# A change to a kernel

A Trainium2 kernel in raw Bass. Each change is traced through the code before it is run; then its result is given, and at the end why.

## The inputs

From the reference program:

~~~python
kernel_name = 'mk_adj_preln_d4_adj_r2_9f3f6d'
~~~

The reference program's inputs, by name, type and shape:

~~~text
x: float32 [8, 1024, 64]
adj: float32 [1024, 1024]
L0_gnn_H: float32 [1024, 64]
L0_gnn_W: float32 [64, 64]
L0_gnn_W_ind: float32 [64, 64]
L0_gnn_a_node: float32 [64]
L0_gnn_a_gn: float32 [64]
L0_gnn_a_ge: float32 [64]
L0_gnn_fcW: float32 [64, 128]
L0_gnn_fcb: float32 [128]
L0_gnn_av: float32 [128]
L1_gnn_W: float32 [64, 64]
L1_gnn_a: float32 [128]
L2_gnn_net_params: float32 [8192]
L3_gnn_Wh: float32 [8, 64, 128]
L3_gnn_bh: float32 [8, 128]
L3_gnn_W_out: float32 [1024, 64]
L3_gnn_b_out: float32 [64]
~~~

## The kernel

This version passes the check below. Parts that the changes do not touch are left out, as marked.

~~~python
from contextlib import ExitStack, contextmanager
import concourse.bass as bass
from concourse import mybir
ALU = mybir.AluOpType
ACT = mybir.ActivationFunctionType
F32 = mybir.dt.float32
F32R = mybir.dt.float32r
BF16 = mybir.dt.bfloat16
AX = mybir.AxisListType.X
P = 128
B, N, F = 8, 1024, 64
NT = N // P
HALF = N // 2
QUARTER = N // 4
HEADS, HID = 8, 128
# ... lines 16 to 20 left out
    def __init__(self, eng, sem, base=0):
        self.eng, self.sem, self.base, self.n = eng, sem, base, 0
# ... lines 23 to 28 left out
    before = nc.snapshot_sems()
# ... lines 30 to 34 left out
def layer_norm(nc, m, name, g):
    with ExitStack() as ctx:
# ... lines 37 to 50 left out
        loaded = nc.alloc_semaphore(name + "_loaded")
# ... lines 52 to 57 left out
        def _(sp):
            sp.wait_ge(cleared, len(g.clear))
            for place, src in g.loads:
                sp.dma_start(place, src).then_inc(loaded, 16)
            sp.wait_ge(loaded, 16 * len(g.loads))
        @block.vector
        def _(dve):
            link = Chain(dve, step)
            for q in range(parts):
                r = slice(q * rp, (q + 1) * rp)
                link(dve.tensor_reduce(mean[:, r], x[:, r, :], AX, ALU.add))
                link(dve.tensor_scalar(mean[:, r], mean[:, r], 1.0 / F, None, ALU.mult))
                dve.tensor_tensor(h[:, r, :], x[:, r, :],
                                  mean[:, r].unsqueeze(2).to_broadcast([P, rp, F]),
                                  ALU.subtract).then_inc(centred, 1)
            for q in range(parts):
                r = slice(q * rp, (q + 1) * rp)
                dve.wait_ge(squared, q + 1)
                ins = dve.tensor_reduce(var[:, r], sq[:, r, :], AX, ALU.add)
                link(ins)
            dve.tensor_scalar(var[:], var[:], 1.0 / F, EPS, ALU.mult, ALU.add).then_inc(var_ready, 1)
# ... lines 79 to 81 left out
            dve.scalar_tensor_tensor(out=h, in0=h, scalar=0.0,
                                     in1=var[:].unsqueeze(2).to_broadcast([P, rows, F]),
                                     op0=ALU.max, op1=ALU.mult)
        @block.scalar
        def _(act):
            for q in range(parts):
                r = slice(q * rp, (q + 1) * rp)
# ... lines 89 to 92 left out
def attention_pipeline(nc, m, ctx, name, vector_tiles):
    a = Mem()
    a.vector_tiles = vector_tiles
    def sb(n, shape, dt=F32):
        return ctx.enter_context(nc.sbuf_tensor(f"{name}_{n}", shape, dt))
    def sem(n):
        return nc.alloc_semaphore(f"{name}_{n}")
# ... lines 100 to 104 left out
    a.row_inv = sb("row_inv", [P, 2, NT])
    a.inv_cols = sb("inv_cols", [P, HALF])
    a.z = sb("z", [P, 2, HALF])
# ... lines 108 to 113 left out
    a.inv_ready = sem("inv_ready")
    a.inv_turned = sem("inv_turned")
    a.inv_copied = sem("inv_copied")
    a.z_ready = sem("z_ready")
    a.z_normed = sem("z_normed")
    return a
def pe_turn(pe, m, a, g, t, first):
    pe.wait_ge(a.exp_ready, g * NT + t + 1)
    for half in range(2):
        if not (first and t == 0):
            pe.wait_ge(a.copied[half], g * NT + t)
        for k in range(4):
            j = half * 4 + k
            ins = pe.transpose(m.ps_turn[:, half, k * P:(k + 1) * P],
                               a.weights[:, t % 3, j * P:(j + 1) * P], m.ident[:])
        ins.then_inc(a.turned[half], 1)
def pe_inverse_rows(pe, m, a, g, par):
    pe.wait_ge(a.inv_ready, g + 1)
    for t in range(NT):
        side, col = t // 2 % 2, t // 4 * QUARTER + t % 2 * P
        ins = pe.matmul(m.ps_misc[side * F:(side + 1) * F, 1, col:col + P],
                        a.row_inv[:, par, t:t + 1].to_broadcast([P, F]), m.ident[:],
                        start=True, stop=True)
    ins.then_inc(a.inv_turned, 1)
def pe_values(pe, m, a, g, half, js, values):
# ... lines 139 to 141 left out
    for j in js:
        for side in range(2):
            i = half * HALF + side * QUARTER
# ... lines 145 to 147 left out
    if half == 1 and js[-1] == NT - 1:
        ins.then_inc(a.z_ready, 1)
# ... lines 150 to 153 left out
def dve_mask(dve, m, a, g, par, t, scores, mask, first, alone=False):
# ... lines 155 to 159 left out
    dve.tensor_tensor_reduce(a.masked[:, t % 2, :], scores, mask, -1.0, HUGE, ALU.add, ALU.min,
# ... lines 161 to 167 left out
def dve_inverse(dve, m, a, g, par):
    dve.wait_ge(a.exp_ready, g * NT + NT)
    dve.reciprocal(a.row_inv[:, par, :], a.row_sum[:, par, :]).then_inc(a.inv_ready, 1)
def dve_normalise(dve, m, a, g, par):
    dve.wait_ge(a.z_ready, g + 1)
    dve.wait_ge(a.inv_copied, g + 1)
    dve.tensor_tensor(a.z[:, par, :], m.ps_misc[:, 0, :], a.inv_cols[:], ALU.mult)\
       .then_inc(a.z_normed, 1)
def act_exp(act, m, a, g, par, t, first):
# ... lines 177 to 179 left out
    act.activation(a.weights[:, t % 3, :], a.masked[:, t % 2, :], ACT.Exp, scale=-1.0,
# ... lines 181 to 193 left out
def split(nc, ctx, name, shape):
    return (ctx.enter_context(nc.sbuf_tensor(name + "_hi", shape, F32R)),
            ctx.enter_context(nc.sbuf_tensor(name + "_lo", shape, F32R)))
def empty_rows(nc, m):
    with ExitStack() as ctx:
# ... lines 199 to 212 left out
        def _(dve):
# ... lines 214 to 220 left out
            dve.tensor_scalar(sign[:], top[:], 0.0, -1.0, ALU.is_gt, ALU.mult).then_inc(found, 1)
            dve.wait_ge(found, 2)
            dve.wait_ge(counted, 1)
            dve.scalar_tensor_tensor(out=m.row_scale[:], in0=m.ps_score[:, 0, 0:NT * B]
                                     .rearrange("p (t b) -> p t b", b=B), scalar=0.0,
                                     in1=sign[:], op0=ALU.is_gt, op1=ALU.mult)
            dve.wait_ge(turned, 1)
            dve.tensor_scalar(m.marks[:], m.ps_score[:, 1, :], ZERO_COL, None, ALU.mult)
        @block.tensor
        def _(pe):
# ... lines 231 to 237 left out
            for t in range(NT):
                ins = pe.matmul(m.ps_score[:, 1, t * P:(t + 1) * P], zero[:, t, :], m.ident[:],
                                start=True, stop=True)
            ins.then_inc(turned, 1)
def last_attention(nc, m, w, d, x_saved):
    name = "hid"
    HEAD_UNITS = B * HEADS
    UNITS = HEAD_UNITS + B
    TILES = UNITS * NT
    Q = 32
    NB = N // Q
    RING = 4
    with ExitStack() as ctx:
        def sb(n, shape, dt=F32):
            return ctx.enter_context(nc.sbuf_tensor(f"{name}_{n}", shape, dt))
        def sem(n):
            return nc.alloc_semaphore(f"{name}_{n}")
# ... lines 255 to 263 left out
        row_inv = sb("row_inv", [P, 2, NT])
        inv_cols = sb("inv_cols", [P, P, NT])
        z = sb("z", [P, N])
        hidden = sb("hidden", [P, N])
        share = sb("share", [P, HALF])
        inv_rows = nc.dram_tensor("hid_inv_rows", (2, P, NT), F32).ap()
        row_space = nc.dram_tensor("hid_row_space", (2 * B, N, F), F32).ap()
        mark_rows = nc.dram_tensor("hid_mark_rows", (B, N), F32).ap()
        masks = sb("masks", [P, 2, N], BF16)
        x_in = wz[:].rearrange("p h d -> p (h d)").rearrange("p (k t f) -> p k t f", k=2, f=F)
        col_mask = sb("col_mask", [P, 2, N], BF16)
        col_flag = sb("col_flag", [P, B, NT], BF16)
# ... lines 276 to 283 stand in the diff
        gram_split = sem("gram_split")
        x_copied = sem("x_copied")
        rows_loaded = sem("rows_loaded")
        out_rows_loaded = sem("out_rows_loaded")
        weights_loaded = sem("weights_loaded")
        rows_saved = sem("rows_saved")
# ... lines 290 to 305 left out
        z_ready = sem("z_ready")
        z_normed = sem("z_normed")
        inv_ready = sem("inv_ready")
# ... lines 309 to 311 left out
        hidden_read = sem("hidden_read")
        hidden_done = sem("hidden_done")
        out_ready = sem("out_ready")
        out_taken = sem("out_taken")
        out_added = sem("out_added")
        rows_turned = sem("rows_turned")
        rows_back = sem("rows_back")
        flag_step = sem("flag_step")
        flags_ready = sem("flags_ready")
# ... lines 321 to 329 stand in the diff
        stored = sem("stored")
        def wide(lo):
            return m.ps_low[:, lo:lo + 2, :].rearrange("p a n -> p (a n)")
        def y_banks(g):
            return 0 if g == 0 else 2
        def prep_bank(n, k):
            return k if n == 0 else 1
        def batch_of(g):
            return g // HEADS if g < HEAD_UNITS else g - HEAD_UNITS
        def turn_back(p):
            if p % HEADS == 2 and HEADS < p < HEAD_UNITS + HEADS:
                return p // HEADS - 1
            return None
# ... lines 343 to 360 stand in the diff
                             allow_slow_non_contiguous=True).then_inc(col_stored, 16)
            def spread_flags(b):
# ... lines 363 to 368 stand in the diff
            def load_x(b):
                if b >= 2:
                    sp.wait_ge(stored, 16 * (b - 1))
                else:
                    sp.wait_ge(hidden_ready, HEAD_UNITS)
                sp.dma_start(x_in[:, b % 2, :, :],
                             x_saved.rearrange("p (t b f) -> p t b f", b=B, f=F)[:, :, b, :])\
                    .then_inc(x_in_loaded, 16)
            def store(b):
                sp.wait_ge(final_ready, b + 1)
                sp.dma_start(d["out"][:, :, b, :], x_in[:, b % 2, :, :]).then_inc(stored, 16)
            def load_marks(b):
                sp.dma_start(m.marks[:], mark_rows[b].rearrange("(a n) -> a n", a=1).to_broadcast([P, N]))\
                  .then_inc(marks_loaded, 16)
            sp.dma_start(mark_rows, m.marks[0:B, :]).then_inc(marks_stored, 16)
            for place, src in w.loads:
                sp.dma_start(place, src).then_inc(weights_loaded, 16)
# ... lines 386 to 395 stand in the diff
                    if g:
                        sp.wait_ge(z_normed, g)
                    sp.dma_start(inv_cols[:].rearrange("p i t -> p (i t)"),
                                 inv_rows[g % 2].rearrange("(a p) t -> a (p t)", a=1).to_broadcast([P, N]))\
                        .then_inc(inv_spread, 16)
                if g % HEADS == HEADS - 3 and g // HEADS + 1 < B:
                    sp.wait_ge(y_split, g + 3)
                    load_marks(g // HEADS + 1)
# ... lines 404 to 420 stand in the diff
                if HEAD_UNITS <= g < UNITS:
                    load_x(g - HEAD_UNITS)
                if HEAD_UNITS - 3 <= g < UNITS - 3:
                    spread_flags(g - HEAD_UNITS + 3)
            sp.wait_ge(stored, 16 * B)
        @block.tensor
        def _(pe):
            def turn_rows(n, part, bank):
                for k in range(4):
                    t = 4 * part + k
                    for c in range(2):
                        ins = pe.matmul(m.ps_low[c * F:(c + 1) * F, bank, k * P:(k + 1) * P],
                                        m.h[:, t, n, :], m.ident[:], start=True, stop=True)
                return ins
            def rows_of_out(b):
                pe.wait_ge(out_added, (HEADS - 1) * (b + 1))
                for t in range(NT):
                    c, k = t // 2, t % 2
                    ins = pe.matmul(m.ps_low[k * F:(k + 1) * F, 1, c * P:(c + 1) * P], m.h[:, t, b, :],
                                    m.ident[:], start=True, stop=True)
                ins.then_inc(rows_turned, 1)
            def project(g):
                if g >= HEAD_UNITS:
                    pe.wait_ge(rows_back, g - HEAD_UNITS + 1)
# ... lines 445 to 448 left out
                for half in range(2):
                    for k in range(2):
                        ins = pe.matmul(m.ps_low[:, y_banks(g) + half, :], gram[k][:, g % HEADS, :],
                                        xs[:, g // HEADS % 2, half * HALF:(half + 1) * HALF],
                                        start=(k == 0), stop=(k == 1))
                ins.then_inc(y_ready, 1)
            def score(i):
# ... lines 456 to 462 left out
                for half in range(2):
                    for k in range(2):
                        ins = pe.matmul(m.ps_score[:, i % 2, half * HALF:(half + 1) * HALF],
                                        xs[:, batch_of(g) % 2, t * P:(t + 1) * P],
                                        y[g % 2][k][:, half * HALF:(half + 1) * HALF],
                                        start=(k == 0), stop=(k == 1))
                ins.then_inc(scores_ready, 1)
            def values(g, part):
                if part == 0:
                    if g >= HEAD_UNITS:
                        pe.wait_ge(out_rows_loaded, 16 * P // Q * (g - HEAD_UNITS + 1))
                    elif g % HEADS == 0:
                        pe.wait_ge(rows_loaded, 16 * P // Q * (g // HEADS + 1))
                    pe.wait_ge(tile_turned, (g + 1) * NT)
                    if g:
                        pe.wait_ge(hidden_read, g)
                    if g + 2 < UNITS:
                        pe.wait_ge(y_copied, g + 3)
                for b in range(part * NB // 4, (part + 1) * NB // 4):
                    c = b % 2
                    for a in range(P // Q):
                        ins = pe.matmul(m.ps_low[c * F:(c + 1) * F, a, 0:NT * Q],
                                        x_rep[a * Q:(a + 1) * Q, batch_of(g) % 2, b, :],
                                        weights_t[a * Q:(a + 1) * Q, g % 2, b, :, :],
# ... lines 487 to 489 left out
            def head_out(g):
                pe.wait_ge(z_normed, g + 1)
                if g:
                    pe.wait_ge(out_taken, g)
                for half in range(2):
                    ins = pe.matmul(m.ps_low[:, half, :], wz[:, g % HEADS, :],
# ... lines 496 to 509 stand in the diff
                pe.wait_ge(z_ready, g + 2)
                for half in range(2):
                    ins = pe.matmul(m.ps_low[half * F:(half + 1) * F, 0, :], wo[:, g % HEADS, :],
                                    hidden[:, half * HALF:(half + 1) * HALF],
                                    start=True, stop=True)
                ins.then_inc(out_ready, 1)
# ... lines 516 to 519 left out
            for h in range(HEADS):
# ... lines 521 to 523 left out
                pe.matmul(m.ps_low[:, h % 2, 0:P], w2, w2, start=True, stop=True).then_inc(gram_ready, 1)
# ... lines 525 to 529 left out
            for g in range(UNITS + 2):
                n, u = g // HEADS + 1, g % HEADS
                for t in range(NT):
                    if g * NT + t + 2 < TILES:
                        score(g * NT + t + 2)
                    if t == 0:
                        if n < B and u in (4, 5):
                            pe.wait_ge(x_split, 2 * n + u - 3)
                        if g and turn_back(g - 1) is not None:
                            pe.wait_ge(rows_back, turn_back(g - 1) + 1)
# ... lines 540 to 543 left out
                    if 2 <= t < 6 and 1 <= g <= UNITS:
                        values(g - 1, t - 2)
                    if t == 6 and n < B and u in (3, 4):
                        pe.wait_ge(z_ready, g)
                        turn_rows(n, u - 3, prep_bank(n, u - 3)).then_inc(x_turned, 1)
                    if t == 6 and turn_back(g) is not None:
                        pe.wait_ge(z_ready, g)
                        rows_of_out(turn_back(g))
                    if t == 6 and 2 <= g < HEAD_UNITS + 2:
                        project_out(g - 2)
                    if t == 7 and g + 2 < UNITS:
                        if g:
                            pe.wait_ge(z_ready, g)
# ... lines 557 to 560 left out
        def _(dve):
            def split_rows(n, part):
                dve.wait_ge(x_hi_ready, 2 * n + part + 1)
                cols = slice(part * HALF, (part + 1) * HALF)
                dve.tensor_tensor(xs[F:P, n % 2, cols], m.ps_low[F:P, prep_bank(n, part), :],
                                  xs[F:P, n % 2, cols], ALU.subtract).then_inc(x_split, 1)
            def find_largest(b):
                dve.wait_ge(rows_back, b + 1)
                dve.tensor_reduce(largest[:, b, :], m.h[:, :, b, :], AX, ALU.max, apply_absolute_value=True)\
                   .then_inc(flag_step, 1)
            def build_mask(i):
                b, t = i // NT - HEAD_UNITS, i % NT
                if t == 0:
                    dve.wait_ge(col_spread, 16 * (b + 1))
# ... lines 575 to 578 left out
            def mask_tile(i):
# ... lines 580 to 583 left out
                if g < HEAD_UNITS:
                    mask, scale = m.mask[:, t, :], m.row_scale[:, t, g // HEADS:g // HEADS + 1]
                else:
                    b = g - HEAD_UNITS
                    dve.wait_ge(mask_built, b * NT + t + 1)
                    mask, scale = masks[:, t % 2, :], row_flag[:, b, t:t + 1]
                dve.tensor_tensor_reduce(ring[:, i % RING, :], m.ps_score[:, i % 2, :], mask, scale, HUGE,
                                         ALU.add, ALU.min,
                                         neg_max[:, g % 2, t:t + 1]).then_inc(masked_ready, 1)
            def turn_tile(i):
                g, t = i // NT, i % NT
                dve.wait_ge(exp_ready, i + 1)
                if t == 0 and g >= 2:
                    dve.wait_ge(values_ready, g - 1)
                dve.transpose(weights_t[:, g % 2, :, t, :],
                              ring[:, i % RING, :].rearrange("p (b j) -> p b j", j=Q)).then_inc(tile_turned, 1)
            def leaky(g):
                dve.wait_ge(hidden_read, g + 1)
# ... lines 602 to 610 stand in the diff
                dve.wait_ge(gram_hi, h + 1)
                dve.tensor_tensor(gram[1][:, h, :], m.ps_low[:, h % 2, 0:P], gram[0][:, h, :],
                                  ALU.subtract).then_inc(gram_split, 1)
            dve.wait_ge(x_copied, 16)
            mask_tile(0)
            mask_tile(1)
            for g in range(UNITS + 2):
                n, u = g // HEADS + 1, g % HEADS
                for t in range(NT):
# ... lines 620 to 626 left out
                    if t == 1 and 1 <= g <= UNITS:
# ... lines 628 to 630 left out
                    if t == 1 and g and turn_back(g - 1) is not None:
                        find_largest(turn_back(g - 1))
# ... lines 633 to 635 left out
        def _(act):
            def round_rows(n, part):
                act.wait_ge(x_turned, 2 * n + part + 1)
                act.copy(xs[:, n % 2, part * HALF:(part + 1) * HALF],
                         m.ps_low[:, prep_bank(n, part), :]).then_inc(x_hi_ready, 1)
            def round_y(g):
# ... lines 642 to 645 left out
                if g >= HEAD_UNITS:
                    act.copy(xs[0:F, g % 2, :], m.ps_low[0:F, 2:4, :].rearrange("p a n -> p (a n)"))
# ... lines 648 to 654 left out
            def exp_tile(i):
                g, t = i // NT, i % NT
                act.wait_ge(masked_ready, i + 1)
                act.activation(ring[:, i % RING, :], ring[:, i % RING, :], ACT.Exp, scale=-1.0,
                               bias=neg_max[:, g % 2, t:t + 1],
                               accum_out=row_sum[:, g % 2, t:t + 1]).then_inc(exp_ready, 1)
            def copy_z(g):
# ... lines 662 to 664 left out
                act.copy(z[:].rearrange("p (t a j) -> p a t j", t=NT, a=P // Q),
                         m.ps_low[:, :, 0:NT * Q].rearrange("p a (t j) -> p a t j", j=Q)).then_inc(z_ready, 1)
            def activate(g):
                act.wait_ge(hidden_ready, g + 1)
                if g:
                    act.wait_ge(out_ready, g)
                act.activation(hidden[:], wide(0), ACT.Identity, bias=bias[:, g % HEADS:g % HEADS + 1])\
                   .then_inc(hidden_read, 1)
            def final_activate(g):
                b = g - HEAD_UNITS
                act.wait_ge(hidden_ready, g + 1)
                act.wait_ge(out_ready, HEAD_UNITS)
# ... lines 677 to 684 stand in the diff
                if adds > 0:
                    act.wait_ge(out_added, adds)
                if g % HEADS == 0:
                    act.copy(m.h[:, :, g // HEADS, :], m.ps_low[:, 0, :].rearrange("p (t f) -> p t f", f=F))\
                        .then_inc(out_taken, 1)
                else:
                    act.copy(share[:], m.ps_low[:, 0, :]).then_inc(out_taken, 1)
            def take_rows(b):
                act.wait_ge(rows_turned, b + 1)
                act.copy(m.h[:, :, b, :].rearrange("p (h c) f -> p h c f", h=2),
                         m.ps_low[:, 1, :].rearrange("p (c h f) -> p h c f", h=2, f=F)).then_inc(rows_back, 1)
            round_rows(0, 0)
            round_rows(0, 1)
            for h in range(HEADS):
                act.wait_ge(gram_ready, h + 1)
                act.copy(gram[0][:, h, :], m.ps_low[:, h % 2, 0:P]).then_inc(gram_hi, 1)
# ... lines 701 to 703 left out
            for g in range(UNITS + 2):
                n, u = g // HEADS + 1, g % HEADS
                for t in range(NT):
                    if g < UNITS:
                        exp_tile(g * NT + t)
                    if t == 0 and g + 1 < UNITS:
# ... lines 710 to 714 left out
                    if t == 3 and HEAD_UNITS <= g + 1 < UNITS:
                        copy_lo(g + 1)
                    if t == 6 and 1 <= g <= UNITS:
# ... lines 718 to 720 left out
                    if t == 6 and turn_back(g) is not None:
                        take_rows(turn_back(g))
                    if t == 6 and n < B and u in (3, 4):
                        round_rows(n, u - 3)
                    if t == 7 and g + 2 < UNITS:
                        round_y(g + 2)
        @block.gpsimd
        def _(pool):
            def split_y(g):
                pool.wait_ge(y_copied, g + 1)
                pool.wait_ge(y_hi, g + 1)
                if g >= HEAD_UNITS:
                    pool.tensor_tensor(y[g % 2][1][:], y_wide[:], y[g % 2][0][:], ALU.subtract)\
# ... lines 734 to 737 left out
                pool.tensor_tensor(y_wide[:], y_wide[:], y[g % 2][0][:], ALU.subtract).then_inc(y_lo, 1)
                pool.wait_ge(y_lo, g + 1)
                pool.tensor_tensor(y[g % 2][1][:], y_wide[:], m.marks[:], ALU.add).then_inc(y_split, 1)
            def normalise(g):
                pool.wait_ge(z_ready, g + 1)
                pool.wait_ge(inv_spread, 16 * (g + 1))
                rows = z[:].rearrange("p (t i) -> p t i", t=NT)
                pool.tensor_tensor(rows, rows, inv_cols[:].rearrange("p i t -> p t i"), ALU.mult)\
                    .then_inc(z_normed, 1)
            def add_out(g):
                if g % HEADS == 0:
                    return
                adds = g - g // HEADS - 1
                pool.wait_ge(out_taken, g + 1)
                if adds > 0:
                    pool.wait_ge(out_added, adds)
# ... lines 754 to 768 stand in the diff
                    .then_inc(flags_ready, 1)
                pool.tensor_scalar(row_flag[:, b, :], largest[:, b, :], 0.0, -1.0, ALU.is_gt, ALU.mult)\
                    .then_inc(flags_ready, 1)
            def add_x(g):
                b = g - HEAD_UNITS
                link = Chain(pool, final_step, b)
                pool.wait_ge(hidden_read, g + 1)
                pool.wait_ge(x_in_loaded, 16 * (b + 1))
# ... lines 777 to 794 stand in the diff
def project(nc, m, ctx, name, weight, width, dests):
    turned = ctx.enter_context(nc.sbuf_tensor(name + "_turned", [P, B // 2, N], F32))
    ready = nc.alloc_semaphore(name + "_ready")
    copied = nc.alloc_semaphore(name + "_copied")
    done = nc.alloc_semaphore(name + "_done")
    taken = [nc.alloc_semaphore(f"{name}_taken{i}") for i in range(2)]
    with ExitStack() as inner:
# ... lines 802 to 804 left out
        def _(pe):
            for q in range(B // 2):
                if q >= 2:
                    pe.wait_ge(copied, q - 1)
                for t in range(NT):
                    ins = pe.transpose(m.ps_score[:, q % 2, t * P:(t + 1) * P],
                                       m.h[:, t, 2 * q:2 * q + 2, :].rearrange("p a f -> p (a f)"),
                                       m.ident[:])
# ... lines 813 to 842 left out
def mix(nc, m, ctx, name, values, finish, act_finish=None):
# ... lines 844 to 848 left out
    with ExitStack() as inner:
# ... lines 850 to 869 left out
        def _(dve):
            for t in range(NT):
                dve.wait_ge(rounded, t + 1)
                dve.tensor_tensor(lo[:, t, :], values(t), hi[:, t, :], ALU.subtract).then_inc(parted, 1)
# ... lines 874 to 876 left out
class Weights:
    def __init__(self, nc, ctx, name):
        self.nc, self.ctx, self.name, self.clear, self.loads = nc, ctx, name, [], []
    def buffer(self, n, shape):
        return self.ctx.enter_context(self.nc.sbuf_tensor(f"{self.name}_{n}", shape, F32))
# ... lines 882 to 935 left out
def graph_layer(nc, m, g):
    with ExitStack() as ctx:
        for r in range(2):
            with ExitStack() as part:
# ... lines 940 to 942 left out
                def finish(dve, t, ps):
# ... lines 944 to 947 left out
                    return dve.scalar_tensor_tensor(out=x, in0=ps, scalar=0.0, in1=x,
                                                    op0=ALU.max, op1=ALU.add)
                mix(nc, m, part, f"gl{r}_m", lambda t: zw[:, t, :, :].rearrange("p b f -> p (b f)"), finish)
def graph_attention_layer(nc, m, g):
    name = "gat"
    with ExitStack() as ctx:
        def sb(n, shape, dt=F32):
            return ctx.enter_context(nc.sbuf_tensor(f"{name}_{n}", shape, dt))
        def sem(n):
            return nc.alloc_semaphore(f"{name}_{n}")
# ... lines 958 to 961 left out
        with ExitStack() as prep:
# ... lines 963 to 966 left out
            def _(pe):
                rows = w_rows[:].rearrange("o a f -> o (a f)")
                pe.matmul(m.ps_misc[:, 0, 0:P], rows, a_cols[:, 1:2].to_broadcast([F, P]),
# ... lines 970 to 973 left out
            def _(dve):
# ... lines 975 to 977 left out
                for k in range(2):
                    half = slice(k * F, (k + 1) * F)
# ... lines 980 to 987 left out
        z_exp = sb("z_exp", [P, HALF])
# ... lines 989 to 998 left out
        def _(pe):
            def spread_e2(u):
                for half in range(2):
                    ins = pe.matmul(m.ps_score[:, u % 2, half * HALF:(half + 1) * HALF],
# ... lines 1003 to 1014 left out
            for u in range(B):
# ... lines 1016 to 1028 left out
                if u:
                    pe.wait_ge(a.z_normed, u)
# ... lines 1031 to 1036 left out
        def _(act):
# ... lines 1038 to 1047 left out
            def exp_z(u):
                act.wait_ge(a.z_normed, u + 1)
# ... lines 1050 to 1072 left out
        def _(dve):
# ... lines 1074 to 1084 left out
            def add(u):
# ... lines 1086 to 1110 left out
def hypergraph_layer(nc, m, g):
    name = "hyp"
    EN = F
    with ExitStack() as ctx:
        def sb(n, shape, dt=F32):
            return ctx.enter_context(nc.sbuf_tensor(f"{name}_{n}", shape, dt))
# ... lines 1117 to 1120 left out
        ones = sb("ones", [P, P])
# ... lines 1122 to 1138 left out
        with ExitStack() as part:
            def psb(n, shape, dt=F32):
                return part.enter_context(nc.sbuf_tensor(f"{name}_{n}", shape, dt))
            def sem(n):
                return nc.alloc_semaphore(f"{name}_{n}")
# ... lines 1144 to 1156 left out
            def _(pe):
# ... lines 1158 to 1163 left out
                for half in range(2):
                    cols = slice(half * HALF, (half + 1) * HALF)
# ... lines 1166 to 1170 left out
                for half in range(2):
                    cols = slice(half * HALF, (half + 1) * HALF)
# ... lines 1173 to 1203 left out
        with ExitStack() as part:
# ... lines 1205 to 1208 left out
            def psb(n, shape, dt=F32):
                return part.enter_context(nc.sbuf_tensor(f"{name}_{n}", shape, dt))
            def sem(n):
                return nc.alloc_semaphore(f"{name}_{n}")
# ... lines 1213 to 1224 left out
            def _(pe):
                def spread_scores(b):
                    if b >= 2:
                        pe.wait_ge(copied, b - 1)
                    for half in range(2):
                        cols = slice(half * HALF, (half + 1) * HALF)
# ... lines 1231 to 1289 left out
            def _(dve):
# ... lines 1291 to 1300 left out
                def scale(b):
                    dve.wait_ge(summed, b + 1)
                    dve.tensor_scalar(edge_rows[:, b, :], m.ps_misc[:, b % 2, 0:F],
                                      row_sum[:, b:b + 1], None, ALU.mult).then_inc(scaled, 1)
# ... lines 1305 to 1321 left out
        with ExitStack() as part:
            def psb(n, shape, dt=F32):
                return part.enter_context(nc.sbuf_tensor(f"{name}_{n}", shape, dt))
            def sem(n):
                return nc.alloc_semaphore(f"{name}_{n}")
# ... lines 1327 to 1330 left out
            hidden = psb("hidden", [P, B, P])
# ... lines 1332 to 1387 left out
            def _(dve):
# ... lines 1389 to 1393 left out
                dve.tensor_copy(rows_t[:].rearrange("p (a b) e -> p a (b e)", a=2),
                                m.ps_score[0:F, :, 0:HALF]).then_inc(copied, 1)
                dve.tensor_copy(elus_t[:].rearrange("p (a b) e -> p a (b e)", a=2),
                                m.ps_score[0:F, :, HALF:N]).then_inc(copied, 1)
# ... lines 1398 to 1414 left out
        with ExitStack() as part:
            def psb(n, shape, dt=F32):
                return part.enter_context(nc.sbuf_tensor(f"{name}_{n}", shape, dt))
            def sem(n):
                return nc.alloc_semaphore(f"{name}_{n}")
# ... lines 1420 to 1424 left out
            share = psb("share", [P, 4, B * F])
# ... lines 1426 to 1449 left out
            def _(pe):
                with pe.Fori(0, slot_count(pe)) as k:
# ... lines 1452 to 1456 left out
                    def row_pair(t):
                        pe.wait_ge(rows_taken, k * NT + max(t + 1, 3))
                        row, away = row_banks(t)
                        cols = slice(t * P, (t + 1) * P)
# ... lines 1461 to 1476 left out
            def _(act):
                with act.Fori(0, slot_count(act)) as k:
                    act.wait_ge(beta_asked, k + 1)
                    act.activation(beta[:], beta[:], ACT.Exp, scale=-1.0).then_inc(beta_exped, 1)
# ... lines 1481 to 1506 left out
            def _(dve):
# ... lines 1508 to 1515 left out
                with dve.Fori(0, slot_count(dve)) as k:
                    link = Chain(dve, step, 2 + k * steps)
                    dve.wait_ge(small_ready, k + 1)
                    dve.tensor_tensor(beta[:], small[:, :, B:2 * B], gate[:], ALU.add).then_inc(beta_asked, 1)
                    dve.wait_ge(coef_taken, k + 1)
                    link(dve.tensor_tensor(coef[:], small[:, :, 0:B], best[:], ALU.subtract))
                    dve.scalar_tensor_tensor(out=coef[:], in0=coef[:], scalar=0.0,
                                             in1=linked[:].unsqueeze(2).to_broadcast([P, NT, B]),
                                             op0=ALU.min, op1=ALU.mult).then_inc(coef_asked, 1)
# ... lines 1525 to 1527 left out
                    def scale_away(t):
# ... lines 1529 to 1531 left out
                        dve.tensor_tensor(by_batch(diff[:, t % 2, :]), by_batch(row_banks(t)[1]),
                                          along(beta, t), ALU.mult).then_inc(diff_ready, 1)
# ... lines 1534 to 1567 left out
def mix_pair(nc, m, name, neighbours, coef_sum, fc_w, fc_b, av):
    with ExitStack() as ctx:
        def sb(n, shape, dt=F32):
            return ctx.enter_context(nc.sbuf_tensor(f"{name}_{n}", shape, dt))
        def sem(n):
            return nc.alloc_semaphore(f"{name}_{n}")
# ... lines 1574 to 1584 left out
        def _(pe):
# ... lines 1586 to 1606 left out
            for b in range(B):
                q = b // 2
                for s in range(2):
# ... lines 1610 to 1613 left out
                    for half in range(2):
                        cols = slice(half * HALF, (half + 1) * HALF)
# ... lines 1616 to 1625 left out
        def _(act):
# ... lines 1627 to 1634 left out
            act.activation(first[:], first[:], ACT.Exp, scale=-1.0).then_inc(exped, 1)
        @block.vector
        def _(dve):
# ... lines 1638 to 1652 left out
            for b in range(B):
# ... lines 1654 to 1659 left out
                dve.tensor_tensor(apart[:, b % 2, :], tanhs[:, b % 2, 0, :], tanhs[:, b % 2, 1, :],
                                  ALU.subtract).then_inc(parted, 1)
# ... lines 1662 to 1674 left out
def load(nc, m, d):
    with ExitStack() as ctx:
# ... lines 1677 to 1680 left out
        def _(sp):
            for t in range(0, NT, 4):
                sp.dma_start(m.x[:, t:t + 4], d["x"][:, t:t + 4]).then_inc(x_loaded, 16)
            sp.wait_ge(x_loaded, 16 * (NT // 4))
        @block.gpsimd
        def _(pool):
            pool.memset(m.ident[:], 0.0).then_inc(zeroed, 1)
# ... lines 1688 to 1690 left out
def prepare_graph(nc, m, adj):
    with ExitStack() as ctx:
# ... lines 1693 to 1712 left out
        def _(dve):
            for t in range(NT):
                dve.tensor_scalar(m.mask[:, t, :], adj[:, t, :], 0.0, NEG, ALU.is_le, ALU.mult)
            dve.tensor_reduce(m.deg_inv[:], adj[:], AX, ALU.add).then_inc(summed, 1)
# ... lines 1717 to 1720 left out
def four_layers(nc, d, stages=None):
    with ExitStack() as ctx:
        m = Mem()
        def sb(n, shape, dt=F32):
            return ctx.enter_context(nc.sbuf_tensor(n, shape, dt))
# ... lines 1726 to 1729 left out
        m.ident = sb("ident", [P, P])
# ... lines 1731 to 1733 left out
        m.ps_low = ctx.enter_context(nc.psum_tensor("ps_low", [P, 4, HALF], F32))
# ... lines 1735 to 1798 left out
~~~

## The check

Each version is built for the chip and then run in the instruction-level simulator with its race detector on. The run must end, and the outputs must be finite and agree with the reference within bounds. A version can fail by a data race, a semaphore race, a deadlock, NaN or inf, wrong values, a read of memory that it has not written, or a refusal by the build. The simulator fills memory that was never written with NaN and refuses most reads of bytes that still belong to an earlier tile.

## Change 1, to the kernel above

~~~diff
--- before.py
+++ after.py
@@ -276,8 +276,10 @@
         row_flag = sb("row_flag", [P, B, NT])
         largest = sb("largest", [P, B, NT])
         fold = sb("fold", [P, F])
-        ones = sb("ones", [P, P], F32R)
-        out_bias = sb("out_bias", [P, F], F32R)
+        out_bias = sb("out_bias", [P, F])
+        shifted = sb("shifted", [P, NT, F])
+        inv_high = sb("inv_high", [P, 2, NT])
+        inv_low = sb("inv_low", [P, 2, NT])
         col_rows = nc.dram_tensor("hid_col_rows", (B, N), BF16).ap()
         gram_ready = sem("gram_ready")
         gram_hi = sem("gram_hi")
@@ -321,9 +323,11 @@
         col_stored = sem("col_stored")
         col_spread = sem("col_spread")
         mask_built = sem("mask_built")
-        bias_cleared = sem("bias_cleared")
         bias_loaded = sem("bias_loaded")
-        bias_ready = sem("bias_ready")
+        rows_shifted = sem("rows_shifted")
+        shifted_saved = sem("shifted_saved")
+        inv_step = sem("inv_step")
+        scales_ready = sem("scales_ready")
         x_in_loaded = sem("x_in_loaded")
         final_step = sem("final_step")
         final_ready = sem("final_ready")
@@ -343,18 +347,22 @@
         block = ctx.enter_context(nc.Block())
         @block.sync
         def _(sp):
-            def load_rows(k, loaded):
-                sp.dma_start(row_space[k].rearrange("(t p) f -> p t f", p=P), m.h[:, :, k % B, :])\
+            def load_rows(n):
+                sp.dma_start(row_space[n].rearrange("(t p) f -> p t f", p=P), m.h[:, :, n, :])\
                   .then_inc(rows_saved, 16)
-                sp.wait_ge(rows_saved, 16 * (k + 1))
+                sp.wait_ge(rows_saved, 16 * (n + 1))
+                replicate(n, rows_loaded)
+            def replicate(k, loaded):
                 for a in range(P // Q):
                     sp.dma_start(x_rep[a * Q:(a + 1) * Q, k % 2, :, :],
                                  row_space[k].rearrange("(b c) f -> c b f", c=Q)).then_inc(loaded, 16)
+            def save_shifted(b):
+                sp.wait_ge(rows_shifted, b + 1)
+                sp.dma_start(row_space[B + b].rearrange("(t p) f -> p t f", p=P), shifted[:])\
+                  .then_inc(shifted_saved, 16)
             def load_bias():
-                sp.wait_ge(bias_cleared, 1)
-                for k in range(2):
-                    sp.dma_start(share[k * Q:k * Q + 1, 0:F],
-                                 d["L3_gnn_b_out"].rearrange("(a f) -> a f", a=1)).then_inc(bias_loaded, 16)
+                sp.dma_start(out_bias[:], d["L3_gnn_b_out"].rearrange("(a f) -> a f", a=1).to_broadcast([P, F]))\
+                  .then_inc(bias_loaded, 16)
             def store_flags(b):
                 sp.wait_ge(flags_ready, 2 * b + 2)
                 sp.dma_start(col_rows[b].rearrange("(t p) -> p t", p=P), col_flag[:, b, :],
@@ -363,6 +371,8 @@
                 sp.wait_ge(col_stored, 16 * (b + 1))
                 if b >= 2:
                     sp.wait_ge(mask_built, (b - 1) * NT)
+                if b:
+                    sp.wait_ge(col_spread, 16 * b)
                 sp.dma_start(col_mask[:, b % 2, :],
                              col_rows[b].rearrange("(a n) -> a n", a=1).to_broadcast([P, N]))\
                     .then_inc(col_spread, 16)
@@ -386,10 +396,10 @@
             sp.dma_start(x_saved, m.x[:].rearrange("p t b f -> p (t b f)")).then_inc(x_copied, 16)
             sp.wait_ge(marks_stored, 16)
             load_marks(0)
-            load_rows(0, rows_loaded)
+            load_rows(0)
             load_bias()
             for g in range(UNITS + 2):
-                if g < UNITS:
+                if g < HEAD_UNITS:
                     sp.wait_ge(inv_ready, g + 1)
                     sp.dma_start(inv_rows[g % 2], row_inv[:, g % 2, :]).then_inc(inv_stored, 16)
                     sp.wait_ge(inv_stored, 16 * (g + 1))
@@ -404,17 +414,18 @@
                 if g % HEADS == 1 and g // HEADS + 1 < B:
                     if g >= HEADS:
                         sp.wait_ge(values_ready, g - 1)
-                    load_rows(g // HEADS + 1, rows_loaded)
+                    load_rows(g // HEADS + 1)
                 if g == HEAD_UNITS - 4:
-                    sp.wait_ge(rows_back, 1)
+                    sp.wait_ge(shifted_saved, 16)
                     sp.wait_ge(values_ready, HEAD_UNITS - HEADS)
-                    load_rows(B, out_rows_loaded)
+                    replicate(B, out_rows_loaded)
                 if HEAD_UNITS <= g < UNITS - 1:
                     b = g - HEAD_UNITS + 1
-                    sp.wait_ge(rows_back, b + 1)
+                    sp.wait_ge(shifted_saved, 16 * (b + 1))
                     sp.wait_ge(values_ready, g)
-                    load_rows(B + b, out_rows_loaded)
+                    replicate(B + b, out_rows_loaded)
                 if g and turn_back(g - 1) is not None:
+                    save_shifted(turn_back(g - 1))
                     store_flags(turn_back(g - 1))
                 if g >= HEAD_UNITS + 2:
                     store(g - HEAD_UNITS - 2)
@@ -496,14 +507,11 @@
                                     z[:, half * HALF:(half + 1) * HALF], start=True, stop=True)
                 ins.then_inc(hidden_ready, 1)
             def final_rows(g):
-                pe.wait_ge(bias_ready, 2)
-                pe.wait_ge(z_normed, g + 1)
+                pe.wait_ge(z_ready, g + 1)
                 pe.wait_ge(out_taken, HEAD_UNITS)
-                pe.matmul(m.ps_low[:, 0, :], ones[:],
-                          out_bias[:].unsqueeze(1).to_broadcast([P, NT, F]), start=True, stop=False)
                 for t in range(NT):
                     ins = pe.matmul(m.ps_low[:, 0, t * F:(t + 1) * F], z[:, t * P:(t + 1) * P], fold[:],
-                                    start=False, stop=(t == NT - 1))
+                                    start=True, stop=True)
                 ins.then_inc(hidden_ready, 1)
             def project_out(g):
                 pe.wait_ge(hidden_done, g + 1)
@@ -602,9 +610,17 @@
                 dve.scalar_tensor_tensor(out=hidden[:], in0=hidden[:], scalar=0.01, in1=hidden[:],
                                          op0=ALU.mult, op1=ALU.max).then_inc(hidden_done, 1)
             def invert(g):
-                if g >= 2:
+                if g >= HEAD_UNITS + 2:
+                    dve.wait_ge(hidden_read, g - 1)
+                elif g >= 2:
                     dve.wait_ge(inv_stored, 16 * (g - 1))
                 dve.reciprocal(row_inv[:, g % 2, :], row_sum[:, g % 2, :]).then_inc(inv_ready, 1)
+                if g >= HEAD_UNITS:
+                    dve.wait_ge(inv_ready, g + 1)
+                    dve.tensor_scalar(inv_high[:, g % 2, :], row_inv[:, g % 2, :], 0.99, None, ALU.mult)\
+                       .then_inc(scales_ready, 1)
+                    dve.tensor_scalar(inv_low[:, g % 2, :], row_inv[:, g % 2, :], 0.01, None, ALU.mult)\
+                       .then_inc(scales_ready, 1)
             split_rows(0, 0)
             split_rows(0, 1)
             for h in range(HEADS):
@@ -677,8 +693,14 @@
                 act.wait_ge(out_added, (HEADS - 1) * B)
                 if b:
                     act.wait_ge(final_ready, b)
-                act.activation(hidden[:, 0:HALF], m.ps_low[:, 0, :], ACT.Relu, scale=0.99)
-                act.activation(share[:], m.ps_low[:, 0, :], ACT.Identity, scale=0.01).then_inc(hidden_read, 1)
+                act.wait_ge(scales_ready, 2 * b + 2)
+                for t in range(NT):
+                    cols = slice(t * F, (t + 1) * F)
+                    act.activation(hidden[:, cols], m.ps_low[:, 0, cols], ACT.Relu,
+                                   scale=inv_high[:, g % 2, t:t + 1])
+                    ins = act.activation(share[:, cols], m.ps_low[:, 0, cols], ACT.Identity,
+                                         scale=inv_low[:, g % 2, t:t + 1])
+                ins.then_inc(hidden_read, 1)
             def take_out(g):
                 act.wait_ge(out_ready, g + 1)
                 adds = g - (g + HEADS - 1) // HEADS
@@ -754,15 +776,14 @@
                 out = m.h[:, :, g // HEADS, :]
                 pool.tensor_tensor(out, out, share[:].rearrange("p (t f) -> p t f", f=F), ALU.add)\
                     .then_inc(out_added, 1)
-            def spread_bias():
-                pool.tensor_scalar(ones[:], m.ident[:], 0.0, 1.0, ALU.mult, ALU.add)
-                pool.tensor_tensor(fold[:], m.ident[:, 0:F], m.ident[:, F:P], ALU.add)
-                pool.wait_ge(bias_loaded, 32)
-                pool.tensor_copy(out_bias[:], share[:, 0:F]).then_inc(bias_ready, 1)
-                pool.wait_ge(bias_ready, 1)
-                pool.tensor_tensor(out_bias[Q:2 * Q, :], share[Q:2 * Q, 0:F], out_bias[Q:2 * Q, :], ALU.subtract)\
-                    .then_inc(bias_ready, 1)
-                pool.wait_ge(bias_ready, 2)
+            def shift_rows(b):
+                if b == 0:
+                    pool.wait_ge(bias_loaded, 16)
+                else:
+                    pool.wait_ge(shifted_saved, 16 * b)
+                pool.wait_ge(rows_back, b + 1)
+                pool.tensor_tensor(shifted[:], m.h[:, :, b, :], out_bias[:].unsqueeze(1).to_broadcast([P, NT, F]),
+                                   ALU.add).then_inc(rows_shifted, 1)
             def find_empty(b):
                 pool.wait_ge(flag_step, b + 1)
                 pool.tensor_scalar(col_flag[:, b, :], largest[:, b, :], 0.0, NEG, ALU.is_equal, ALU.mult)\
@@ -777,18 +798,17 @@
                 x = x_in[:, b % 2, :, :].rearrange("p t f -> p (t f)")
                 link(pool.tensor_tensor(x, x, share[:], ALU.add))
                 pool.tensor_tensor(x, x, hidden[:, 0:HALF], ALU.add).then_inc(final_ready, 1)
-            pool.memset(share[:, 0:F], 0.0).then_inc(bias_cleared, 1)
+            pool.tensor_tensor(fold[:], m.ident[:, 0:F], m.ident[:, F:P], ALU.add)
             split_y(0)
             for g in range(UNITS + 2):
                 if g + 1 < UNITS:
                     split_y(g + 1)
-                if g == 1:
-                    spread_bias()
                 if g >= HEAD_UNITS + 2:
                     add_x(g - 2)
                 if g and turn_back(g - 1) is not None:
+                    shift_rows(turn_back(g - 1))
                     find_empty(turn_back(g - 1))
-                if 1 <= g <= UNITS:
+                if 1 <= g <= HEAD_UNITS:
                     normalise(g - 1)
                 if 2 <= g < HEAD_UNITS + 2:
                     add_out(g - 2)
~~~

### Trace

1. The diff in order.
- Buffers: `ones` goes and `out_bias` becomes F32. `shifted` [P, NT, F], `inv_high` and `inv_low` [P, 2, NT] are new.
- Semaphores: `bias_cleared` and `bias_ready` go. `rows_shifted`, `shifted_saved`, `inv_step` and `scales_ready` come.
- SP: `load_rows` splits into save and `replicate`. `save_shifted`, a direct broadcast `load_bias` and a `col_spread` wait are added. The inverse DMAs stop at HEAD_UNITS = 64.
- PE `final_rows`: waits on `z_ready`, with eight independent matmuls into `ps_low` bank 0.
- DVE `invert`: new wait, two scale products.
- ACT `final_activate`: sixteen per-tile activations with scale operands.
- Pool: `fold` early, `shift_rows` added, `normalise` only for units 0 to 63.

2. Does the arithmetic still hold? `z` is stored `(t a j)`, so `z[:, t*P:(t+1)*P]` as stationary operand puts row p of tile t on partition p. `row_sum[:, g % 2, t:t + 1]` has the same partition and tile, so `inv_high[:, g % 2, t:t + 1]` scales the right rows. The scale is positive, so 0.99·relu plus 0.01·x is the leaky form as before. The bias is now added to the value rows, and a weighted mean whose weights sum to one returns it unchanged. Scores use `m.h` through `rows_of_out`'s path, which `shifted` does not touch.

3. `final_rows` flags: each matmul has `start=True, stop=True` on its own 64 columns of bank 0. A start clears the bank's written bits, not its data, and nothing later accumulates. The eight results survive.

4. Bank 0 users around `final_rows(g)`. `values(g)` wrote banks 0 to 3, and `copy_z(g)` read them before `z_ready` reached g+1, which PE now awaits. `final_activate(g-1)` read bank 0, and `values(g)` earlier on PE had `pe.wait_ge(hidden_read, g)`. `rows_of_out` and `take_rows` use bank 1, and `project` uses banks 2 and 3 for g>0. No two engines meet on bank 0.

5. Who still waits on `z_normed` past 64? `head_out` goes to unit 63, needing 64. SP's `sp.wait_ge(z_normed, g)` now sits under `g < HEAD_UNITS`. `normalise(g - 1)` with g up to 64 gives exactly 64 increments, and `inv_spread` gets 64 DMAs. The counts meet. `copy_z`'s waits are left out; it must order against PE's read of `z`, which `z_normed` never gave.

6. `invert` slots. g=64: `inv_stored` ≥ 1008, unit 62's DMA done, slot 0 free. g=65: ≥ 1024, which is all 64 stores. g=66: `hidden_read` ≥ 65, so `final_activate(64)` has finished with slot 0's scales. g=71: ≥ 70, unit 69. `dve.wait_ge(inv_ready, g + 1)` orders the reciprocal before the products. `final_activate` waits `2 * b + 2`: 2 for b=0, 16 for b=7, and DVE makes 16. Could it hang? The wait for unit g is on a final step two units back, whose own scales were issued earlier on DVE. No loop.

7. `hidden` and `share` with one increment on the last of sixteen: ACT's queue is strict FIFO and the increment is on the last activation. The first write comes after `out_ready` 64 and `out_added` 56; later ones come after `final_ready` b. Pool reads after `hidden_read` g+1. [P, 1] fp32 scales are ordinary ACTIVATE operands.

8. `fold` lost its guard `bias_ready` ≥ 2. Pool writes it first, and no increment is attached. PE reaches it at unit 64, after `z_normed` 64 in `head_out(63)`, incremented by a much later Pool instruction that itself followed semaphore round trips. Completion of every earlier Pool share by then is carried by that chain; the old code also left the `fold` instruction itself without an increment.

9. `shifted`: turn-back p = 10, 18, ..., 66 gives b = 0..7. Pool at loop 11 waits `bias_loaded` 16 and `rows_back` 1 (ACT loop 10), writes, increments `rows_shifted` to 1. SP loop 11 awaits 1 and saves to `row_space[8]`. b=1 at loop 19 waits `shifted_saved` 16 first, so the buffer is free; b=7 at loop 67 waits 112. `find_empty` just below already depended on `rows_back`, so Pool gains no new cycle. `m.h` batch b has no later writer after `take_rows(b)`.

10. `replicate` timing. g=60: `shifted_saved` 16, from loop 11. g=64: 32, from loop 19. g=70: 128, from loop 67. Each save is issued only after the previous one landed, through Pool, so these counts are unambiguous. `x_rep` slots: unit 64+b overwrites unit 62+b, and `values_ready` g = 63+b covers it; at g=60, `values_ready` 56 frees slot 0 after batch 6.

11. SP lost the `inv_stored` round trip in loops 64 and up. Does that let DMAs on one semaphore mix? `replicate(B + 1)` at loop 64 and `replicate(B + 2)` at 65 share `out_rows_loaded`; between them stands `values_ready` 65, which implies only count 64, while `values(65)` awaits 128. `load_x(0)` and `load_x(1)` on `x_in_loaded` are alike. The Trainium skill's DMA page warns that two in-flight DMAs on one semaphore can fill each other's count. By waits on those semaphores the old loop had the same pair: its loop 65 awaited `z_normed` 65 and `inv_stored`, neither of which is completion of the earlier copies. What was removed is a wait on a later DMA of the same queue, which that page says does not prove earlier ones landed. In time, `values_ready` 64 and 65 put a whole unit of eight tiles between the groups. So this is a residual exposure, narrowed in margin but not newly created in kind.

12. `spread_flags`: the extra `col_spread` 16·b wait awaits an already issued DMA; at b=3 it is 48, from loop 63. It cannot hang.

13. `load_x` and `store` at the tail: loop 66 stores b=0 after `final_ready` 1, then `load_x(2)` waits `stored` 16. This is unchanged and does not rely on the removed waits.

14. `load_bias`: `out_bias` is filled on all 128 partitions by a [P, F] fp32 broadcast, awaited by `bias_loaded` 16 before its first reader. Pool instructions touch SBUF only. `share` no longer carries the bias, and its first writer is now `take_out`.

15. Space: `ones` frees 512 bytes; `shifted` 2048 and the scales 128 come, so about 1.6 KiB more per partition. The total cannot be formed from the printed lines.

16. Weighing: counts, slots and banks close. The riskiest new access is ACT's read of `inv_high` and `inv_low`, closed by `act.wait_ge(scales_ready, 2 * b + 2)` and, for reuse, by `dve.wait_ge(hidden_read, g - 1)`. The shared DMA counts in loops 64 to 70 are the main doubt, as a semaphore race. A pass is the likelier forecast.

Verdict before the run: it passes the check (chance of passing: 72 in 100).

### Result

The version failed with a semaphore race.

~~~text
SemaphoreRace: PE (I-18708) waits for semaphore $105 hid_out_rows_loaded >= 128, which can be met by SP (I-6190) (incremented it to 80), SP (I-6191) (incremented it to 96), SP (I-6192) (incremented it to 112), SP (I-6193) (incremented it to 128) and also by SP (I-6202) (incremented it to 144), SP (I-6203) (incremented it to 160), SP (I-6204) (incremented it to 176), SP (I-6205) (incremented it to 192): on hardware the wait may pass after either.
~~~

## Trying a fix

Step 11 found it: `replicate(B + 1)` brings `out_rows_loaded` to 128, yet `replicate(B + 2)`, counted to 192, waits for neither those increments nor `values(65)`. SP must await the earlier count. `x_in_loaded` has the same slip between successive `load_x` calls.

~~~diff
--- before.py
+++ after.py
@@ -378,4 +378,6 @@
                     .then_inc(col_spread, 16)
             def load_x(b):
+                if b:
+                    sp.wait_ge(x_in_loaded, 16 * b)
                 if b >= 2:
                     sp.wait_ge(stored, 16 * (b - 1))
@@ -424,4 +426,5 @@
                     sp.wait_ge(shifted_saved, 16 * (b + 1))
                     sp.wait_ge(values_ready, g)
+                    sp.wait_ge(out_rows_loaded, 16 * P // Q * b)
                     replicate(B + b, out_rows_loaded)
                 if g and turn_back(g - 1) is not None:
~~~

Before batch b, SP now awaits 64·b on `out_rows_loaded` and 16·b on `x_in_loaded`, exactly what was issued earlier, so each later increment follows all the counted ones. Both waits concern DMAs already issued by SP, so they close no cycle. No buffer or semaphore is added. What remains is a fault hidden by the first message, such as a left-out wait in `copy_z` or the unmarked write of `fold`; a pass is likelier. Chance of passing: 82 in 100.

The patched version passed the check.

The run confirms that the two waits together pass the check; the patched version was not run on a chip. The first wait cures the reported fault. It gives up the overlap of one `replicate` group with the next at loops 65 and 66, where the kernel before the change had none either, and keeps all of the change. The `x_in_loaded` hunk was not tested alone. From b = 2 on it likely adds no order, since the awaited `store` DMA follows the earlier load. The slip that the try saw between successive `load_x` calls is thus likely only between `load_x(0)` and `load_x(1)`.

## Why change 1 failed

The rule behind the message: an increment that a wait does not count must be ordered after the wait, or after the increments that the wait counts. Here the increments to 144 through 192 were ordered after neither.

Before the change, loop 65 issued the `inv_rows` store and the `rows_saved` save after the first group and waited for each in full. Change 1 limits the store to `g < HEAD_UNITS` and moves the save to `save_shifted`, so both waits leave this place.

A chip could be harmed: the Trainium skill's DMA page reports stale reads when two DMAs in flight share a semaphore. Here a unit of work separates the groups, so a stale `x_rep` read would be rare (not run).

The trace in hindsight. Step 11 found the exact pair and semaphore, then dismissed it. It said the removed wait was on "a later DMA of the same queue, which that page says does not prove earlier ones landed". The page's example is a later k = 1 DMA. The removed `inv_rows` store has 128 rows as its slowest dimension, so k = 16, and each engine's increment is a strongly ordered write that lands after that engine's earlier writes. Its full count therefore did cover the earlier `replicate`, and the exposure was new rather than "narrowed in margin". The step's list of what the old loop 65 awaited also left out the full `rows_saved` wait inside `load_rows`. The step then leaned on elapsed time, which orders nothing.

Step 12 read the new `sp.wait_ge(col_spread, 16 * b)` only for a hang. It is the same kind of guard, and its absence for `out_rows_loaded` was visible.

Step 11's second pair, `load_x(0)` and `load_x(1)` on `x_in_loaded`, was likely racy too, though the message does not name it. The patched version guards it with `sp.wait_ge(x_in_loaded, 16 * b)`.

To carry over. When a change removes a DMA and its full-count wait from a loop, check each other semaphore shared by successive DMAs there: where a consumer waits for the earlier group's count and not only for the total, the next group must still be issued either after a wait that proves that the earlier group landed, or after the consumer's wait on the earlier group has passed. Judge a full-count wait on a later DMA of the same queue by its k, since with k = 16 it covers the earlier writes of all sixteen engines.
